# A change to a kernel

A Trainium2 kernel in Tile. Each change is traced through the code before it is run; then its result is given, and at the end why.

## The inputs

From the reference program:

~~~python
kernel_name = 'mk_gps_d4_gnn_r8_b511d7'
~~~

The reference program's inputs, by name, type and shape:

~~~text
x: float32 [512, 768]
src: int32 [8704]
dst: int32 [8704]
edge_attr_256: float32 [8704, 256]
edge_type_3: int32 [8704]
edge_type_4: int32 [8704]
L0_gnn_Wn: float32 [768, 768]
L0_gnn_bn: float32 [768]
L0_gnn_We: float32 [768, 256]
L0_gnn_be: float32 [768]
L0_gnn_W1: float32 [3, 768, 1536]
L0_gnn_b1: float32 [3, 768]
L0_gnn_ln_g: float32 [3, 768]
L0_gnn_ln_b: float32 [3, 768]
L0_gnn_W2: float32 [3, 768, 768]
L0_gnn_b2: float32 [3, 768]
L0_gnn_Wqkv: float32 [2304, 768]
L0_gnn_bqkv: float32 [2304]
L0_gnn_Wo: float32 [768, 768]
L0_gnn_bo: float32 [768]
L0_mix_qkv_w: float32 [2304, 768]
L0_mix_qkv_b: float32 [2304]
L0_mix_proj_w: float32 [768, 768]
L0_mix_proj_b: float32 [768]
L0_mix_rf: float32 [256, 96]
L0_ffn_Ws: float32 [768, 8]
L0_ffn_bs: float32 [8]
L0_ffn_W1: float32 [8, 768, 384]
L0_ffn_b1: float32 [8, 384]
L0_ffn_W2: float32 [8, 384, 768]
L0_ffn_b2: float32 [8, 768]
L1_gnn_W1: float32 [3, 768, 768]
L1_gnn_q1: float32 [768, 4]
L1_gnn_k1: float32 [768, 4]
L1_gnn_b1: float32 [768]
L1_gnn_W2: float32 [3, 768, 768]
L1_gnn_q2: float32 [768, 1]
L1_gnn_k2: float32 [768, 1]
L1_gnn_b2: float32 [768]
L1_mix_W_qkv: float32 [768, 2304]
L1_mix_W_proj: float32 [768, 768]
L1_mix_b_proj: float32 [768]
L1_mix_gamma: float32 [768]
L1_mix_beta: float32 [768]
L1_mix_random_features: float32 [256, 64]
L1_ffn_in_weight: float32 [384, 768]
L1_ffn_in_bias: float32 [384]
L1_ffn_out_weight: float32 [384, 768]
L2_gnn_W1: float32 [4, 768, 768]
L2_gnn_root1: float32 [768, 768]
L2_gnn_b1: float32 [768]
L2_gnn_W2: float32 [4, 768, 768]
L2_gnn_root2: float32 [768, 768]
L2_gnn_b2: float32 [768]
L2_gnn_W3: float32 [4, 768, 768]
L2_gnn_root3: float32 [768, 768]
L2_gnn_b3: float32 [768]
L2_mix_w_qkv: float32 [768, 2304]
L2_mix_w_proj: float32 [768, 768]
L2_mix_b_proj: float32 [768]
L2_ffn_Wg: float32 [768, 8]
L2_ffn_W1: float32 [8, 768, 384]
L2_ffn_b1: float32 [8, 384]
L2_ffn_W2: float32 [8, 384, 768]
L2_ffn_b2: float32 [8, 768]
L3_gnn_W_fc: float32 [64, 64]
L3_gnn_attn_l: float32 [12, 64]
L3_gnn_attn_r: float32 [12, 64]
L3_gnn_W_res: float32 [64, 64]
L3_mix_w_qkv: float32 [768, 2304]
L3_mix_w_proj: float32 [768, 768]
L3_mix_b_proj: float32 [768]
L3_ffn_gate_weight: float32 [16, 768]
L3_ffn_Wg: float32 [16, 3072, 768]
L3_ffn_Wu: float32 [16, 3072, 768]
L3_ffn_Wd: float32 [16, 768, 3072]
L3_ffn_Ws_g: float32 [1536, 768]
L3_ffn_Ws_u: float32 [1536, 768]
L3_ffn_Ws_d: float32 [768, 1536]
~~~

## The kernel

This version passes the check below. Parts that the changes do not touch are left out, as marked.

~~~python
from contextlib import ExitStack, nullcontext
import numpy as np
import concourse.bass as bass
import concourse.tile as tile
from concourse import mybir
from concourse._compat import with_exitstack
from concourse.masks import make_identity
F32 = mybir.dt.float32
BF16 = mybir.dt.bfloat16
F32R = mybir.dt.float32r
I16 = mybir.dt.int16
I32 = mybir.dt.int32
# ... lines 13 to 18 left out
P = 128
N = 512
NT = N // P
D = 768
KC = D // P
HW = 384
# ... lines 25 to 37 left out
HB = P // 2
# ... lines 39 to 66 left out
def _layout(i):
# ... lines 68 to 84 left out
    a["g0_bo"] = np.ascontiguousarray(i["L0_gnn_bo"][None])
# ... lines 86 to 92 left out
    a["m0_wqkv"] = _qkv(i["L0_mix_qkv_w"].T)
    a["m0_wp"] = _blocks(i["L0_mix_proj_w"].T)
    a["m0_bv"] = np.ascontiguousarray(i["L0_mix_qkv_b"][None, 2 * D :])
    a["m0_bp"] = np.ascontiguousarray(i["L0_mix_proj_b"][None])
# ... lines 97 to 112 left out
    a["m1_wp"] = _blocks(i["L1_mix_W_proj"])
    a["m1_bp"] = np.ascontiguousarray(i["L1_mix_b_proj"][None])
# ... lines 115 to 124 left out
    for m, n in (("m2", "L2_mix"), ("m3", "L3_mix")):
        a[m + "_wqkv"] = _blocks(i[n + "_w_qkv"])
        a[m + "_wp"] = _blocks(i[n + "_w_proj"])
        a[m + "_bp"] = np.ascontiguousarray(i[n + "_b_proj"][None])
# ... lines 129 to 142 left out
    at, off = {}, 0
    for n, m in cols.items():
        at[n] = (off, m.shape[1])
# ... lines 146 to 148 left out
class Net:
    def __init__(self, ctx, tc, dram, at, out):
        self.tc, self.nc, self.d, self.at, self.out = tc, tc.nc, dram, at, out
# ... lines 152 to 159 left out
        self.rowp = self.cr.enter_context(tc.tile_pool(name="rowp", bufs=2, side="right"))
# ... lines 161 to 169 left out
        nc.gpsimd.iota(self.io, pattern=[[1, N]], base=0, channel_multiplier=0)
        nc.gpsimd.dma_start(self.x, dram["x"].rearrange("(t p) d -> p t d", p=P))
        nc.gpsimd.dma_start(self.cols, dram["cols"])
# ... lines 173 to 181 stand in the diff
        self.ones = keep.tile([P, P], F32, name="ones")
        nc.gpsimd.memset(self.ones, 1.0)
        self.eps = keep.tile([P, 1], F32, name="eps")
# ... lines 185 to 211 left out
    def col(self, name, k=0, n=1, parts=P):
        o, w = self.at[name]
        assert k + n <= w
        return self.cols[:parts, o + k : o + k + n]
    def copy(self, out, in_):
        self.turn ^= 1
        if self.turn:
            self.nc.vector.tensor_copy(out, in_)
        else:
            self.nc.scalar.copy(out, in_)
    def w(self, ap, pool=None):
        parts, n = ap.shape
        t = (pool or self.wp).tile([P, WB], F32, tag="w", name="w")
        with self.tc.issue_after(self.fed) if self.early else nullcontext():
            i = self.nc.sync.dma_start(t[:parts, :n], ap)
        self.early = max(self.early - 1, 0)
        if self.gate is not None:
# ... lines 229 to 233 left out
        return t
    def wk(self, ap, pool=None):
        return self.w(ap, pool).rearrange("p (k n) -> p k n", k=KC)
    def wr(self, ap, pool=None):
        return self.w(ap, pool).rearrange("p (k n) -> p k n", k=3)
    def row(self, ap, n=D, parts=1):
# ... lines 240 to 253 stand in the diff
        sub(rest, row, out[:n])
        copies[1](mid, rest)
        sub(out[64 : 64 + n], rest, mid)
        copies[2](out[32 : 32 + n], mid)
    @property
    def copies(self):
        return [self.nc.scalar.copy] * 3
    def spread(self, j):
        return self.sel[:, j : j + 1].to_broadcast([96, P])
    def bcast(self, pool, ap, name):
        t = pool.tile([P, D], F32, name=name)
        self.nc.gpsimd.dma_start(t, bass.AP(tensor=ap.tensor, offset=ap.offset, ap=[[0, P], [1, D]]))
        return t
    def fm(self, blocks, xT, done, nbs=None):
        for nb in range(blocks.shape[0]) if nbs is None else nbs:
            ws = [self.wk(blocks[nb, kb]) for kb in range(blocks.shape[1])]
            for f in range(3):
                p = self.ps()
                self.acc(p, [(ws[k // KC][:, k % KC, f * P : (f + 1) * P], xT[k]) for k in range(len(xT))])
                done(nb * 3 + f, p)
    def fm3(self, blocks, ops, done, nbs, pool, bias=None):
        for nb in nbs:
            w = self.wk(blocks[nb, 0])
            for f in range(3):
# ... lines 278 to 281 left out
                rest = pool.tile([P, N], F32, name="rest") if pool else self.rest()
                if bias is None:
                    self.nc.scalar.activation(rest, q, AF.Copy, scale=-1.0 / TIMES)
# ... lines 285 to 300 stand in the diff
            i = self.nc.tensor.matmul(out, a, b, start=n == 0, stop=n == len(pairs) - 1)
        return i
    def narrow(self, w, xs):
        p = self.ps()
        for k in range(KC):
            g = 32 * (k % 4)
            self.nc.tensor.matmul(p[g : g + 32], w[:, k, :], xs[k], start=k < 4, stop=k + 4 >= KC)
# ... lines 308 to 327 left out
    def to_fm_last(self, x, out):
# ... lines 329 to 335 left out
        with self.tc.issue_after(self.scaled):
            for f in (2, 5):
                nc.vector.tensor_copy(out[:, f, :cut], ps[f][:, :cut])
        for f in range(0, KC, 3):
# ... lines 340 to 345 left out
            else:
                with self.tc.issue_after(i.ins):
                    i = nc.scalar.copy(*at)
        return i.ins
    def to_tm(self, xT, done):
        for t in range(NT):
            for nb in range(2):
                p = self.ps()
                for f in range(3):
                    self.tr(p[:, f * P : (f + 1) * P], xT[:, nb * 3 + f, t * P : (t + 1) * P])
                done(t, nb, p[:, :HW])
    def chunks(self, xT):
        return [xT[:, k, :] for k in range(xT.shape[1])]
# ... lines 359 to 372 left out
    def add_x(self, t, nb, p):
        xs = self.x[:, t, nb * HW : (nb + 1) * HW]
        self.nc.vector.tensor_add(xs, xs, p)
    def add_x_stats(self, t, nb, p):
        at = slice(nb * HW, (nb + 1) * HW)
        self.add_x(t, nb, p)
# ... lines 379 to 396 left out
    def edges(self, one, raw, worths):
# ... lines 398 to 403 left out
        for n, terms in enumerate(worths):
            for m, (e, u, v) in enumerate(terms):
                to = add if m else worth[:, n, :]
# ... lines 407 to 410 left out
    def counts(self, AT, EFT, deg, tmp, ones, meanwhile, then):
# ... lines 412 to 416 left out
        with ExitStack() as c:
            one = c.enter_context(tc.tile_pool(name="c_one", bufs=1))
            ep = c.enter_context(tc.tile_pool(name="c_e", bufs=8))
            sp = c.enter_context(tc.tile_pool(name="c_s", bufs=6))
# ... lines 421 to 442 left out
            def digits(k):
# ... lines 444 to 447 left out
                R = dg.tile([P, 3, N], BF16, name="R", bufs=1)
# ... lines 449 to 467 left out
            for j in range(EJ):
# ... lines 469 to 473 left out
                for b in _tiles(j, HB):
# ... lines 475 to 477 left out
                    to = sp.tile([P, 2, HB], BF16, name="to")
# ... lines 479 to 531 left out
    def counts_any(self, AT, EFT):
        nc, tc = self.nc, self.tc
        with ExitStack() as c:
            one = c.enter_context(tc.tile_pool(name="a_one", bufs=1))
            sp = c.enter_context(tc.tile_pool(name="a_s", bufs=1))
# ... lines 537 to 544 left out
            def finish(h, t, n, a1, b1, a0, b0):
# ... lines 546 to 554 left out
                R = res.tile([P, 3, N], I16, name="R")
# ... lines 556 to 560 left out
                nc.vector.scalar_tensor_tensor(b1, b1, 2 * OFF, b0, OP.add, OP.add)
                nc.scalar.copy(R[:, 1, :], b1)
                nc.vector.tensor_sub(a1, A, a1)
                nc.vector.tensor_sub(R[:, 2, :], a1, b1)
# ... lines 565 to 628 left out
    def mix0(self, xnT, checked, held, bv):
        nc, tc, d = self.nc, self.tc, self.d
        scale = 96 ** -0.5
        xs = self.chunks(xnT)
        with ExitStack() as outer, ExitStack() as c:
            attn = outer.enter_context(tc.tile_pool(name="m0_attn", bufs=1)).tile([P, NT, D], F32, name="attn")
            one = c.enter_context(tc.tile_pool(name="m0_one", bufs=1))
            two = c.enter_context(tc.tile_pool(name="m0_two", bufs=2))
# ... lines 637 to 639 left out
            half = one.tile([96, 32], F32, name="half")
            nc.gpsimd.memset(half, -0.5)
            v = one.tile([P, NT, 8, 97], F32, name="v")
# ... lines 643 to 650 stand in the diff
                qk = one.tile([97, 2, 4, N], F32, name="qk")
                for s, b in ((0, "m0_bq"), (1, "m0_bk")):
                    self.heads(d["m0_wqkv"][2 * s + g, 0], xs, qk[:96, s], b, g, scale)
                    sq = []
                    for h in range(4):
                        sq.append(two.tile([96, N], F32, name="sq", bufs=4))
                        nc.scalar.activation(sq[h], qk[:96, s, h, :], AF.Square)
# ... lines 658 to 660 left out
                    for h in range(4):
                        self.copy(qk[96:97, s, h, :], p[32 * h : 32 * h + 1])
                    if g + s == 0:
                        checked()
                for h in range(4):
                    hh = g * 4 + h
                    fk = two.tile([P, NT, 256], F32, name="fk")
                    for u in range(2):
                        p = self.ps()
                        for t in range(2):
                            at = slice((2 * u + t) * P, (2 * u + t + 1) * P)
                            self.acc(p[:, t * 256 : (t + 1) * 256], [(qk[:, 1, h, at], rf)])
                        nc.scalar.activation(fk[:, 2 * u : 2 * u + 2, :], p.rearrange("p (t m) -> p t m", t=2), AF.Exp)
                    fq = two.tile([P, 2, N], F32, name="fq")
                    for m in range(2):
                        p = self.ps()
                        self.acc(p, [(rf[:, m * P : (m + 1) * P], qk[:, 0, h, :])])
# ... lines 678 to 693 left out
                    with ExitStack() as e:
                        for i in loads if hh == 6 else ():
                            e.enter_context(tc.issue_after(i.ins))
# ... lines 697 to 702 left out
            aT = outer.enter_context(tc.tile_pool(name="m0_aT", bufs=1)).tile([P, KC, N], F32, name="aT")
            self.to_fm(attn, aT)
            with tc.issue_after(self.after):
                self.rest_of_mix = self.in_units(aT, xnT)
                next(self.rest_of_mix)
            self.operands(ops, lambda k: (xnT[:, k, :], self.rest(), None))
            for k in range(KC):
# ... lines 710 to 723 stand in the diff
    def heads(self, block, xs, out, b, g, scale):
        w = self.wk(block)
        for i in range(3):
            p = self.ps()
            self.acc(p, [(w[:, k, i * P : (i + 1) * P], xs[k]) for k in range(KC)])
            bias = self.col(b, 3 * g + i)
            for to, at in ((out[:, i, :], slice(0, 96)), (out[32 * i : 32 * i + 32, 3, :], slice(96, P))):
                self.nc.vector.tensor_scalar(to, p[at], bias[at], scale, OP.add, OP.mult)
    def project(self, c, attn, m, done=None, aT=None):
# ... lines 733 to 739 stand in the diff
            one = c.enter_context(tc.tile_pool(name="g0_one", bufs=1))
            parts = one.tile([P, NT, 2, D], F32R, tag="parts", name="parts")
            EFP = self.features(one, EFT, deg)
            def split(t, nb, v):
                at = slice(nb * HW, (nb + 1) * HW)
                nc.scalar.copy(parts[:, t, 0, at], v)
                nc.vector.tensor_sub(parts[:, t, 1, at], v, parts[:, t, 0, at].bitcast(F32))
# ... lines 747 to 754 left out
            for l in range(3):
                slices = self.sliced([d["g0_w1"][l][nb, kb] for kb in range(2) for nb in range(2)])
                ready = [next(slices) for _ in range(2)]
                def product(n, done=None):
                    first = [(0, k) for k in range(KC - 1)] + [(1, k) for k in range(KC - 2)]
                    last = [(0, KC - 1), (1, KC - 2), (1, KC - 1)]
                    for os in ((0, 1), (2,), (3,), (4,), (5,)):
                        ws, tops = [], [self.ps() for _ in os]
                        for _ in os:
                            ready.append(next(slices, None))
                            ws.append(ready.pop(0))
                        def top(pairs):
                            for w, p in zip(ws, tops):
                                for i, k in pairs:
                                    nc.tensor.matmul(p, w[:, i, k], ops[:, i, k, :], start=i + k == 0, stop=i + k == KC)
                        def rest():
                            for o, w in zip(os, ws):
# ... lines 772 to 787 left out
                        if done:
                            done(os[-1])
                product(0)
                def gathered(f):
                    p = self.ps()
                    at = slice(f * P, (f + 1) * P)
                    self.acc(p, [(parts[:, t, i, at], AT[:, t, :]) for t in range(NT) for i in range(2)])
# ... lines 795 to 797 left out
                both = one.tile([P, 2, KC, N], F32, tag="parts", name="both")
                h, hT = both[:, 0].rearrange("p k n -> p (k n)").rearrange("p (t d) -> p t d", t=NT), both[:, 1]
                seconds = []
                def turned(nb):
                    for t in range(NT):
# ... lines 803 to 809 left out
                        else:
                            seconds.append(p[:, :HW])
                    return i.ins
                def done(o):
                    if o == 4:
                        turned(0)
                product(1, done)
# ... lines 817 to 821 left out
                for _ in range(2):
                    with tc.issue_after(last):
                        last = next(self.rest_of_mix)
                for f in range(KC):
                    p = self.ps()
                    for t in range(NT):
                        with tc.issue_after(last):
# ... lines 829 to 831 left out
                self.fm(d["g0_w2"][l], self.chunks(hT),
                        lambda f, p: nc.vector.scalar_tensor_tensor(
                            nodesT[:, f, :], p, self.col("g0_b2", l * KC + f), nodesT[:, f, :], OP.add, OP.add))
                if l < 2:
                    parts = one.tile([P, NT, 2, D], F32R, tag="parts", name="parts")
                    self.operands(ops, lambda k: (nodesT[:, k, :], self.rest(), None))
                    self.to_tm_halves(nodesT, split)
                else:
                    self.to_tm(nodesT, self.add_x)
    def gnn0_any(self, nodesT, xnT, ops, EFT):
        nc, tc, d = self.nc, self.tc, self.d
        with ExitStack() as c:
# ... lines 844 to 859 left out
            self.fm(d["g0_wn"], self.chunks(xnT),
                    lambda f, p: nc.vector.tensor_scalar(nodesT[:, f, :], p, self.col("g0_bn", f), None, OP.add))
            self.to_tm(nodesT, put_nodes)
# ... lines 863 to 876 stand in the diff
                        for t in range(NT):
                            self.tr(p[:, t * P : (t + 1) * P], h[:, t, f * P : (f + 1) * P])
                        nc.scalar.activation(hT[:, f, :], p, AF.Relu, bias=self.col("g0_lb", l * KC + f),
                                             scale=self.col("g0_lg", l * KC + f))
                    self.fm(d["g0_w2"][l], self.chunks(hT),
# ... lines 882 to 885 left out
    def attention0(self, nodesT, bv):
        nc, tc, d = self.nc, self.tc, self.d
        ns = self.chunks(nodesT)
        with ExitStack() as c:
            att = c.enter_context(tc.tile_pool(name="g0_att", bufs=1))
            two = c.enter_context(tc.tile_pool(name="g0_two", bufs=2))
            with tc.issue_after(self.after):
                self.padded(self.wq1, 1, 4)
# ... lines 894 to 901 stand in the diff
                    self.heads(d["g0_wqkv"][2 * s + g, 0], ns, qk[:, s], b, g, scale)
                for h in range(4):
# ... lines 904 to 906 left out
                    for t in range(NT):
                        p = self.ps()
                        self.acc(p, [(qk[:, 0, h, t * P : (t + 1) * P], qk[:, 1, h, :])])
# ... lines 910 to 924 left out
                    if h < 3:
                        self.copy(aT[:96, 3 * g + h, :], p[:96])
# ... lines 927 to 933 stand in the diff
        with ExitStack() as c:
            one = c.enter_context(tc.tile_pool(name=f + "_one", bufs=1))
            two = c.enter_context(tc.tile_pool(name=f + "_two", bufs=2))
# ... lines 937 to 945 left out
            xs = self.chunks(xnT)
            p = self.narrow(wg, xs)
            loT = one.tile([P, N], F32, name="loT")
            if bs is None:
# ... lines 950 to 956 left out
            if fill:
                with tc.issue_after(last):
# ... lines 959 to 972 left out
            with tc.issue_after(last):
                self.acc(p[:, :32], [(self.lower, gf)])
                last = self.acc(p[:, 32:64], [(self.onesb, gf)]).ins
            if fill:
                with tc.issue_after(last):
# ... lines 978 to 989 left out
            which = one.tile([P, NB, 1], F32, name="which")
# ... lines 991 to 993 left out
            nc.vector.tensor_reduce(which, over, AX.X, OP.add)
            rows = one.tile([P, NB], I32, name="rows")
            nc.vector.tensor_scalar(rows, which[:, :, 0], float(P), self.me, OP.mult, OP.add)
            beg = one.tile([P, E], F32, name="beg")
            nc.vector.tensor_sub(beg, end, bl)
            at = one.tile([P, NT, E], F32, name="at")
# ... lines 1000 to 1011 left out
            slot = one.tile([P, NT], I32, name="slot")
            nc.vector.tensor_mul(slot, behind[:, :, 0], left[:, :, 0])
# ... lines 1014 to 1021 left out
            with tc.issue_after(last):
# ... lines 1023 to 1027 left out
            if fill:
                with tc.issue_after(last):
# ... lines 1030 to 1035 left out
            with tc.issue_after(placed):
                nc.vector.tensor_tensor(own, self.io8[:, None, :].to_broadcast([P, NB, E]),
                                        which.to_broadcast([P, NB, E]), OP.is_equal)
            b1 = one.tile([P, NB, 3, E], F32, name="b1")
            nc.vector.tensor_mul(b1, own[:, :, None, :].to_broadcast([P, NB, 3, E]),
                                 self.col(f + "_b1", 0, 3 * E).rearrange("p (e k) -> p k e", e=E)[:, None, :, :]
                                 .to_broadcast([P, NB, 3, E]))
            bias = one.tile([P, NB, 3, 1], F32, name="bias")
            nc.vector.tensor_reduce(bias, b1, AX.X, OP.add)
# ... lines 1045 to 1051 left out
            gT = one.tile([8, N], F32, name="gT")
# ... lines 1053 to 1055 left out
            nc.vector.tensor_copy(gT, p[:8])
# ... lines 1057 to 1064 left out
            diag = one.tile([P, 2, P], F32, name="diag")
            for t in range(2):
                nc.vector.tensor_scalar(diag[:, t, :], self.ident, left[:, 2 + t, :], None, OP.mult)
# ... lines 1068 to 1074 stand in the diff
                return t, nc.gpsimd.indirect_dma_start(
                    out=t, out_offset=None, in_=table.rearrange("e p n -> (e p) n"),
                    in_offset=bass.IndirectOffsetOnAxis(ap=rows[:, i : i + 1], axis=0))
            def gather(i):
                xb = two.tile([P, D], F32, name="xb", bufs=3)
                return xb, nc.gpsimd.indirect_dma_start(
                    out=xb, out_offset=None, in_=there, in_offset=bass.IndirectOffsetOnAxis(ap=who[:, i : i + 1], axis=0))
            W1, W2 = d[f + "_w1"], d[f + "_w2"]
            sent = None
            def send(fn, *args):
                nonlocal sent
                with tc.issue_after(sent) if sent else nullcontext():
# ... lines 1087 to 1132 left out
            for i in range(NA - 1):
# ... lines 1134 to 1138 left out
                after = send(pick, W2, i + 1)
# ... lines 1140 to 1145 left out
                w2 = after
# ... lines 1147 to 1153 left out
            for t in range(NT):
                ys.append(two.tile([P, D], F32, name="yb", bufs=NT))
                i = nc.gpsimd.indirect_dma_start(out=ys[t], out_offset=None, in_=back,
                                                 in_offset=bass.IndirectOffsetOnAxis(ap=slot[:, t : t + 1], axis=0))
# ... lines 1158 to 1218 left out
    def edge_softmax(self, c, qk, qk3, R, H, name):
        nc = self.nc
        one = c.enter_context(self.tc.tile_pool(name=name + "_es1", bufs=1))
        two = c.enter_context(self.tc.tile_pool(name=name + "_es2", bufs=2))
# ... lines 1223 to 1225 left out
        mid = one.tile([2 * R * H, N], BF16, name="mid")
# ... lines 1227 to 1256 left out
    def edge_rows(self, one, two, q, k, k2, top, rows, mid, R, H):
# ... lines 1258 to 1281 left out
        self.parts(rows, p[:n], rest[:n], mid, self.copies, nc.vector.tensor_sub)
    def mix1(self, aT, xnT):
        nc, tc, d = self.nc, self.tc, self.d
        xs = self.chunks(xnT)
        with ExitStack() as c:
            one = c.enter_context(tc.tile_pool(name="m1_one", bufs=1))
            two = c.enter_context(tc.tile_pool(name="m1_two", bufs=2))
# ... lines 1289 to 1295 left out
            def put_v(t, nb, p):
                h = (nb - 4) * 6
                self.copy(v[:, t, h : h + 6, :64], p.rearrange("p (h d) -> p h d", h=6))
            self.tm(d["m1_wqkv"], xs, put_v, nbs=(4, 5))
            for g in range(2):
                ext = one.tile([P, 2, 6, N], F32, name="ext")
                for s in range(2):
# ... lines 1303 to 1308 left out
                    self.fm(d["m1_wqkv"], xs, put, nbs=(2 * s + g,))
# ... lines 1310 to 1339 left out
            self.to_fm(attn, aT)
    def mix1_end(self, c, y, aT):
        nc, d = self.nc, self.d
        one = c.enter_context(self.tc.tile_pool(name="m1_end", bufs=1, side="right"))
        ga = self.bcast(one, d["m1_ga"], "ga")
        be = self.bcast(one, d["m1_be"], "be")
        for t in range(NT):
            nc.gpsimd.tensor_add(self.x[:, t, :], self.x[:, t, :], be)
# ... lines 1348 to 1354 stand in the diff
            nc.gpsimd.tensor_add(self.x[:, t, :], self.x[:, t, :], y[:, t, :])
    def padded(self, wq, l, H):
# ... lines 1357 to 1360 left out
    def fold(self, wq, l, H):
        nc, d = self.nc, self.d
        def products(vt, ps, kb, js, ws):
            for j in js:
                for nb in range(2):
                    for r in range(3):
                        i = nc.tensor.matmul(ps[nb][32 * r : 32 * r + 32, :HW], wq[:, 3 * kb + j, :],
                                             ws[r][:, j, nb * HW : (nb + 1) * HW],
# ... lines 1369 to 1373 left out
        def in_parts(temp):
            vt = temp.tile([96, D], F32, name="vt")
            ps, ws = [], []
            def part(n):
                if n == 0:
                    ps.extend(self.ps() for _ in range(2))
                if n < 2:
                    ws.append([self.wr(d[f"g1_t{l}"][r, n]) for r in range(3)])
                kb = n // 2
                return products(vt, ps, kb, ((0,), (1, 2), (0, 1, 2))[n], ws[kb])
# ... lines 1384 to 1392 left out
    def rgat(self, xT, l, H, V, C, done, between=None):
        nc, tc, d = self.nc, self.tc, self.d
        F, J = D // H, 6 * H
        with ExitStack() as c:
# ... lines 1397 to 1399 left out
            qk = one.tile([P, NT, 3, 2 * H], F32, name="qk")
# ... lines 1401 to 1403 left out
            mp = c.enter_context(tc.tile_pool(name=f"g1_{l}m", bufs=2))
            masks = []
            for r in range(3):
                masks.append(mp.tile([P, NT, N], BF16, name="mask"))
                nc.gpsimd.dma_start(masks[r], self.M16[r])
            most, ready, head, mid = self.edge_softmax(c, qk, qk3, 3, H, f"g1_{l}")
            BUFS = 12 if H == 1 else 10
            pt = c.enter_context(tc.tile_pool(name=f"g1_{l}p", bufs=BUFS))
            p = self.narrow(V, self.chunks(xT))
# ... lines 1413 to 1415 left out
            def side():
                p = self.ps()
                self.acc(p[:J], [(self.fours[:, :J], qkT)])
                nc.scalar.copy(qk.rearrange("p t r h -> p t (r h)"), self.narrow_tm(qkT, J))
                self.parts(qk3, p[:J], qkT[:J], mid, self.copies, nc.vector.tensor_sub)
# ... lines 1421 to 1428 left out
                while len(made) < BUFS:
                    for _ in range(2):
                        made.append(next(tiles))
                    yield
            beside = side()
            for r in range(3):
# ... lines 1435 to 1439 left out
                self.tm(d[f"g1_w{l}"][r], self.chunks(xT), put)
# ... lines 1441 to 1460 left out
            else:
                parts = [(HW, D + 1), (0, HW)]
# ... lines 1463 to 1475 left out
    def gnn1(self, V1, xnT):
        nc, tc, d = self.nc, self.tc, self.d
        with ExitStack() as c:
# ... lines 1479 to 1483 left out
            b1 = self.bcast(one, d["g1_b1"], "bias")
# ... lines 1485 to 1494 left out
            def put(t, o, p, z):
                at = slice(o, o + p.shape[1])
                nc.vector.scalar_tensor_tensor(h[:, t, at], p, z, b1[:, at], OP.mult, OP.add)
# ... lines 1498 to 1514 left out
            b2 = self.bcast(one, d["g1_b2"], "bias")
            for t in range(NT):
                nc.gpsimd.tensor_add(self.x[:, t, :], self.x[:, t, :], b2)
            def put2(t, o, p, z):
                xs = self.x[:, t, o : o + p.shape[1]]
                nc.vector.scalar_tensor_tensor(xs, p, z, xs, OP.mult, OP.add)
            self.rgat(hT, 2, 1, V2, C, put2)
    def ffn1(self):
        nc, tc, d = self.nc, self.tc, self.d
        with tc.tile_pool(name="f1", bufs=1) as one:
# ... lines 1525 to 1534 left out
            for t in range(NT):
                for nb in range(2):
# ... lines 1537 to 1539 left out
                    self.add_x(t, nb, p[:, :HW])
    def mix2(self, xnT, ops):
        nc, tc, d = self.nc, self.tc, self.d
        xs = self.chunks(xnT)
        with ExitStack() as c:
            one = c.enter_context(tc.tile_pool(name="m2_one", bufs=1))
            two = c.enter_context(tc.tile_pool(name="m2_two", bufs=2))
# ... lines 1547 to 1558 left out
            self.tm(d["m2_wqkv"], xs, lambda t, nb, p: elu1(k[:, t, (nb - 2) * HW : (nb - 1) * HW], p), nbs=(2, 3))
            self.tm(d["m2_wqkv"], xs, lambda t, nb, p: self.copy(
                v[:, t, (nb - 4) * 3 : (nb - 3) * 3, :P], p.rearrange("p (f d) -> p f d", f=3)), nbs=(4, 5))
            def put_q(f, p, q):
                e = two.tile([P, N], F32, name="e")
                nc.vector.scalar_tensor_tensor(qT[:, f, :], p, 1.0 + 1.0 / TIMES, q, OP.mult, OP.add)
                nc.vector.tensor_scalar(e, qT[:, f, :], 0.0, None, OP.min)
# ... lines 1566 to 1571 stand in the diff
                p = self.ps()
                self.acc(p[:, : P + 1], [(k[:, t, f * P : (f + 1) * P], v[:, t, f, :]) for t in range(NT)])
                for a in range(2):
# ... lines 1575 to 1585 left out
            self.project(c, attn, "m2", aT=k.rearrange("p t d -> p (t d)").rearrange("p (f n) -> p f n", f=KC))
# ... lines 1587 to 1593 left out
    def operands(self, ops, source):
        nc, tc, begun = self.nc, self.tc, []
        for k in range(KC + 2):
            if k < KC:
# ... lines 1598 to 1600 left out
                begun.append((low, i))
            if k > 1:
                top, x, dif = (ops[:, i, k - 2, :] for i in range(3))
                with tc.issue_after(begun[min(k - 1, KC - 1)][1]):
                    nc.scalar.activation(x, begun[k - 2][0], AF.Copy, scale=TIMES)
                with tc.issue_after(turned) if turned else nullcontext():
                    nc.vector.tensor_sub(dif, top.bitcast(F32), x.bitcast(F32))
        return turned
    def rest(self):
        return self.rowp.tile([P, N], F32, tag="row", name="low")
# ... lines 1611 to 1619 left out
    def sliced(self, blocks):
        w = self.wk(blocks[0])
        for i in range(len(blocks)):
            for f in range(3):
                yield self.thirds(w, f)
                if f == 0 and i + 1 < len(blocks):
                    after = self.wk(blocks[i + 1])
            w = after
    def to_tm_halves(self, xT, done, halves=range(2)):
        for nb in halves:
            for t in range(NT):
                p = self.ps()
                for f in range(3):
                    self.tr(p[:, f * P : (f + 1) * P], xT[:, nb * 3 + f, t * P : (t + 1) * P])
                done(t, nb, p[:, :HW])
    def gnn2_small(self, xn, xnT, ops):
        nc, tc, d = self.nc, self.tc, self.d
        with ExitStack() as c:
# ... lines 1638 to 1640 left out
            parts = one.tile([P, NT, 2, D], F32R, name="parts")
# ... lines 1642 to 1646 left out
            def split(t, nb, v):
                at = slice(nb * HW, (nb + 1) * HW)
                nc.scalar.copy(parts[:, t, 0, at], v)
                nc.vector.tensor_sub(parts[:, t, 1, at], v, parts[:, t, 0, at].bitcast(F32))
            for l in range(3):
# ... lines 1652 to 1655 left out
                def product(n):
                    def part(o, w, pairs):
                        for i, k in pairs:
# ... lines 1659 to 1673 left out
                    for os in ((0, 1), (2,), (3,), (4,), (5,)):
                        ws = []
# ... lines 1676 to 1717 left out
    def gnn2_any(self, xn, xnT):
        nc, tc, d = self.nc, self.tc, self.d
        with ExitStack() as c:
            one = c.enter_context(tc.tile_pool(name="g2_one", bufs=1))
            two = c.enter_context(tc.tile_pool(name="g2_two", bufs=2))
# ... lines 1723 to 1727 left out
            for l in range(3):
                outs = [self.ps() for _ in range(KC)]
                def product(blocks, xT, first, last):
                    for nb in range(2):
                        w = self.wk(blocks[nb, 0])
                        for f in range(3):
                            for k in range(KC):
                                nc.tensor.matmul(outs[nb * 3 + f], w[:, k, f * P : (f + 1) * P], xT[:, k, :],
                                                 start=first and k == 0, stop=last and k == KC - 1)
                def gather(r):
                    aT = two.tile([P, KC, N], F32, name="aT", bufs=1)
                    for f in range(KC):
# ... lines 1740 to 1742 left out
                        nc.vector.tensor_mul(aT[:, f, :], inv[:, r, :], p)
                    return aT
# ... lines 1745 to 1762 left out
    def last_two(self, xn, xnT, out, V):
        nc, tc, d = self.nc, self.tc, self.d
        there = self.dp.tile([N, D], F32, name="f3_there")
        xs = self.chunks(xnT)
        with ExitStack() as c:
            one = c.enter_context(tc.tile_pool(name="m3_one", bufs=1))
            two = c.enter_context(tc.tile_pool(name="m3_two", bufs=2))
# ... lines 1770 to 1772 left out
            qk = one.tile([P, 2, KC, N], F32, name="qk")
# ... lines 1774 to 1777 left out
            def put(f, p):
                a, f = divmod(f, KC)
                if a == 2:
                    nc.vector.tensor_mul(qk[:, 0, f, :], qk[:, 0, f, :], p)
                else:
                    nc.scalar.activation(qk[:, a, f, :], p, AF.Identity, accum_out=s[:, 0, a, f : f + 1])
# ... lines 1784 to 1787 left out
            self.fm(d["m3_wqkv"], xs, put, nbs=(0, 1, 2, 3))
# ... lines 1789 to 1795 left out
            for f in range(KC):
                q, k = qk[:, 0, f, :], qk[:, 1, f, :]
                nc.scalar.activation(k, k, AF.Copy, scale=rn[:, 1, f : f + 1])
                nc.vector.scalar_tensor_tensor(q, q, f0[:, f : f + 1], k, OP.mult, OP.mult)
                nc.gpsimd.tensor_mul(q, q, k)
# ... lines 1801 to 1813 stand in the diff
                if over:
                    while len(ready) <= t:
                        u = len(ready)
                        self.norm1(self.x, out, u)
                        nc.gpsimd.dma_start(there[u * P : (u + 1) * P, :], out[:, u, :])
                        ready.append(t)
            assert over
        return there
    def fold3(self, one):
        nc, d = self.nc, self.d
        H = 12
# ... lines 1825 to 1839 left out
    def gnn3(self, c, xnT, V):
        nc, tc, d = self.nc, self.tc, self.d
        H, E = 12, 64
        one = c.enter_context(tc.tile_pool(name="g3_one", bufs=1))
        two = c.enter_context(tc.tile_pool(name="g3_two", bufs=2))
# ... lines 1845 to 1858 left out
        qk = one.tile([P, NT, 1, 2 * H], F32, name="qk")
        qk3 = one.tile([96, N], BF16, name="qk3")
        nc.gpsimd.memset(qk3, 0.0)
        most, ready, head, mid = self.edge_softmax(c, qk, qk3, 1, H, "g3")
        pt = c.enter_context(tc.tile_pool(name="g3_pt", bufs=10))
        p = self.narrow(V, self.chunks(xnT))
        nc.scalar.copy(qkT, p)
        for t in range(NT):
# ... lines 1867 to 1873 left out
            if t == 0:
                q = self.ps()
                self.acc(q[: 2 * H], [(self.fours[:, : 2 * H], qkT)])
                nc.scalar.copy(qk[:, :, 0, :], self.narrow_tm(qkT, 2 * H))
                self.parts(qk3, q[: 2 * H], qkT[: 2 * H], mid, self.copies, nc.vector.tensor_sub)
# ... lines 1879 to 1897 left out
        def add(at, ag):
            xs = self.x[:, :, at]
            nc.vector.scalar_tensor_tensor(xs, ag, 0.0, xs, OP.max, OP.add)
        held, sums = None, None
        for h in range(H):
            ws = []
# ... lines 1904 to 1911 left out
        after = gather(H - 1, held)
# ... lines 1913 to 1915 left out
    def ffn3(self, xnT, gate, there, turned):
        nc, tc, d = self.nc, self.tc, self.d
        NX, CAP = 16, 64
        with ExitStack() as c:
            late = c.enter_context(tc.tile_pool(name="f3_late", bufs=2))
            two = c.enter_context(tc.tile_pool(name="f3_two", bufs=2))
            one = c.enter_context(tc.tile_pool(name="f3_one", bufs=1))
            tail = c.enter_context(tc.tile_pool(name="f3_m", bufs=2))
            sp = c.enter_context(tc.tile_pool(name="f3_s", bufs=5))
# ... lines 1925 to 1938 left out
            above = one.tile([P, NT, NX], F32, name="above")
            counted = one.tile([P, 2, NT, 3], F32, name="counted")
            nc.gpsimd.memset(counted, 0.0)
            before = one.tile([P, P], BF16, name="before")
# ... lines 1943 to 2091 left out
            for q in range(1, 8):
                i = 8 * (q - 1)
                beside[i].append((rank, 2 * q))
                beside[i + 1].append((rank, 2 * q + 1))
                beside[i + 2] += [(choose, q), (fetch, q)]
                beside[i + 5].append((turn, q))
            for q in range(8):
                beside[8 * q + 4].append((way, q))
                if q < 7:
                    for t in range(NT):
                        beside[8 * q + 8 + t].append((back, q, t))
# ... lines 2103 to 2112 left out
            with tc.issue_after(last.ins):
                last = shared(0, 0)
            choose(0)
            with tc.issue_after(last.ins):
                last = shared(0, 1, lambda: fetch(0))
            with tc.issue_after(last.ins):
# ... lines 2119 to 2122 left out
            for i, (q, n) in enumerate(steps):
# ... lines 2124 to 2127 left out
                ws = up_w(*steps[i + 1]) if i + 1 < len(steps) else None
                wd = down_w(q, n)
                after = up(*steps[i + 1], ws) if i + 1 < len(steps) else None
                down(q, n, held, wd, po)
                held = after
# ... lines 2133 to 2141 left out
def tile_net(ctx, tc, dram, at, out, only=ALL):
    net = Net(ctx, tc, dram, at, out)
    nc = tc.nc
    def normed(pool):
        xn = pool.tile([P, NT, D], F32, name="xn")
        xnT = pool.tile([P, KC, N], F32, name="xnT")
        net.norm(net.x, xn)
        net.to_fm(xn, xnT)
        return xn, xnT
    with ExitStack() as ck, ExitStack() as c0:
# ... lines 2152 to 2158 left out
        with tc.tile_pool(name="L0", bufs=1) as pool:
            right = ExitStack()
            xn = right.enter_context(tc.tile_pool(name="L0n", bufs=1, side="right")).tile([P, NT, D], F32, name="xn")
            xnT = pool.tile([P, KC, N], F32, name="xnT")
# ... lines 2163 to 2169 stand in the diff
                        nc.vector.bn_stats(net.stats[:, t, h, :], net.x[:, t, h * HW : (h + 1) * HW])
                    mv, r = net.norm_from(net.stats, t)
                    nc.scalar.activation(xn[:, t, :], net.x[:, t, :], AF.Identity, bias=mv, scale=r)
            checked = net.counts(AT, EFT, deg, tmp, ones, meanwhile(), lambda: net.to_fm(xn, xnT))
# ... lines 2174 to 2185 stand in the diff
        net.attention0(nodesT, bv0)
    with tc.tile_pool(name="L1", bufs=1) as pool, ExitStack() as keep:
        right = keep.enter_context(tc.tile_pool(name="L1n", bufs=1, side="right"))
        xn = right.tile([P, NT, D], F32, name="xn")
        xnT = pool.tile([P, KC, N], F32, name="xnT")
        in_parts, turn = net.fold(net.wq1, 1, 4)
        vt, part = in_parts(right)
        net.moe("f0", AF.Gelu, xn, xnT, net.gate_of(right, "f0_wg"), "f0_bs", fill=part)
        right = keep.enter_context(tc.tile_pool(name="L1a", bufs=1, side="right"))
        aT = right.tile([P, KC, N], F32, name="aT")
        V1 = pool.tile([P, KC, 32], F32, name="V1")
        nc.gpsimd.memset(V1, 0.0)
        net.to_fm(xn, xnT)
        turn(V1, vt)
        net.mix1(aT, xnT)
        with ExitStack() as e:
            net.mix1_end(e, xn, aT)
        keep.close()
        net.gnn1(V1, xnT)
    if "ffn1" in only:
        net.ffn1()
    with tc.tile_pool(name="L2", bufs=1) as pool:
        xn, xnT = normed(pool)
        ops = pool.tile([P, 3, KC, N], F32R, name="ops")
        if "mix2" in only:
            net.mix2(xnT, ops)
        if "gnn2" in only:
            net.gnn2(xn, xnT, ops)
    with tc.tile_pool(name="f3_x", bufs=1) as last:
        xnT = last.tile([P, KC, N], F32, name="xnT")
        gate = net.gate_of(last, "f3_gw")
        with tc.tile_pool(name="f3_n", bufs=1) as p2:
            xn = p2.tile([P, NT, D], F32, name="xn")
            V, folded = net.fold3(p2)
            net.moe("f2", AF.Silu, xn, xnT, net.gate_of(p2, "f2_wg"), later=folded, known=True)
            there = net.last_two(xn, xnT, xn, V)
            turned = net.to_fm_last(xn, xnT)
        net.ffn3(xnT, gate, there, turned)
def build(arrays, at, only=ALL):
# ... lines 2225 to 2227 left out
    for name, a in arrays.items():
        maps[f"in_{name}_dram"] = a
        dram[name] = nc.dram_tensor(f"in_{name}_dram", a.shape, mybir.dt.from_np(a.dtype), kind="ExternalInput").ap()
# ... lines 2231 to 2236 left out
    arrays, at = _layout({k: np.asarray(v) for k, v in inputs.items()})
# ... lines 2238 to 2240 left out
~~~

## The check

Each version is built for the chip and then run in the instruction-level simulator with its race detector on. The run must end, and the outputs must be finite and agree with the reference within bounds. A version can fail by a data race, a semaphore race, a deadlock, NaN or inf, wrong values, a read of memory that it has not written, or a refusal by the build. The simulator fills memory that was never written with NaN and refuses most reads of bytes that still belong to an earlier tile. Tile gives a tile its slot at its first write; tiles of one tag take their slots in the order in which the code first writes them, while other ready work may be reordered; a deadlock over slots is found when the kernel is built.

## Change 1, to the kernel above

~~~diff
--- before.py
+++ after.py
@@ -173,9 +173,6 @@
         self.ident = keep.tile([P, P], F32, name="ident")
         make_identity(nc, self.ident)
         self.sel = keep.tile([96, 32], BF16, name="sel")
-        self.bias3 = self.rowp.tile([96, 2, D], BF16, name="bias3", bufs=1)
-        nc.gpsimd.memset(self.bias3, 0.0)
-        self.which = 0
         self.fours = keep.tile([P, 32], F32, name="fours")
         for i in range(4):
             nc.gpsimd.tensor_copy(self.fours[32 * i : 32 * i + 32, :], self.ident[32 * i : 32 * i + 32, 32 * i : 32 * i + 32])
@@ -240,14 +237,15 @@
         t = self.rowp.tile([8, D], F32, tag="row", name="row")
         self.nc.gpsimd.dma_start(t[:parts, :n], ap)
         return t
-    def bias(self, ap, n=D, copies=None, sub=None):
-        t = self.row(ap, n)
-        mid = self.rowp.tile([1, D], BF16, name="mid", bufs=1)
-        self.which ^= 1
-        out = self.bias3[:, self.which, :n]
-        self.parts(out, t[:1, :n], t[:1, :n], mid[:, :n], copies or [self.nc.gpsimd.tensor_copy] * 3,
-                   sub or self.nc.gpsimd.tensor_sub)
-        return out
+    def wide(self, ap):
+        t = self.rowp.tile([P, D], F32, tag="wide", name="wide", bufs=1)
+        self.nc.gpsimd.dma_start(t, bass.AP(tensor=ap.tensor, offset=ap.offset, ap=[[0, P], [1, D]]))
+        return t
+    def add_rows(self, to, *names):
+        for n in names:
+            b = self.wide(self.d[n])
+            for t in range(NT):
+                self.nc.gpsimd.tensor_add(to[:, t, :], to[:, t, :], b)
     def parts(self, out, row, rest, mid, copies, sub):
         n = row.shape[0]
         copies[0](out[:n], row)
@@ -285,16 +283,12 @@
                 else:
                     self.nc.scalar.activation(rest, q, AF.Identity, scale=-1.0 / TIMES, bias=self.col(bias, nb * 3 + f))
                 done(nb * 3 + f, p, rest)
-    def tm(self, blocks, xT, done, bias=None, nbs=None, bias_at=0):
+    def tm(self, blocks, xT, done, nbs=None):
         for nb in range(blocks.shape[0]) if nbs is None else nbs:
             ws = [self.wk(blocks[nb, kb]) for kb in range(blocks.shape[1])]
             for t in range(NT):
                 p = self.ps()
-                pairs = [(xT[k][:, t * P : (t + 1) * P], ws[k // KC][:, k % KC, :]) for k in range(len(xT))]
-                if bias is not None:
-                    o = nb * HW - bias_at
-                    pairs.append((self.spread(0), bias[:, o : o + HW]))
-                self.acc(p[:, :HW], pairs)
+                self.acc(p[:, :HW], [(xT[k][:, t * P : (t + 1) * P], ws[k // KC][:, k % KC, :]) for k in range(len(xT))])
                 done(t, nb, p[:, :HW])
     def acc(self, out, pairs):
         for n, (a, b) in enumerate(pairs):
@@ -643,8 +637,11 @@
             nc.gpsimd.memset(v[:, :, :, 96:97], 1.0)
             def put_v(t, nb, p):
                 h = (nb - 4) * 4
-                self.copy(v[:, t, h : h + 4, :96], p.rearrange("p (h d) -> p h d", h=4))
-            self.tm(d["m0_wqkv"], xs, put_v, bv, nbs=(4, 5), bias_at=2 * D)
+                nc.vector.tensor_add(v[:, t, h : h + 4, :96], p.rearrange("p (h d) -> p h d", h=4),
+                                     bv[:, h * 96 : (h + 4) * 96].rearrange("p (h d) -> p h d", h=4))
+            self.tm(d["m0_wqkv"], xs, put_v, nbs=(4, 5))
+            with tc.issue_after(self.after):
+                self.add_rows(self.x, "m0_bp", "g0_bo")
             for g in range(2):
                 if g:
                     loads, (self.wrong,) = nc.values_load_multi_w_load_instructions(self.big[:1], min_val=0, max_val=1)
@@ -710,14 +707,12 @@
                 nc.gpsimd.tensor_copy(xnT[:, k, :], aT[:, k, :])
         return ops
     def in_units(self, aT, later, first=0):
-        bias = self.bias(self.d["m0_bp"])
         for n in range(first, 8):
             nb, t = divmod(n, 4)
             if n < 2 or n % 2 == 0:
                 w = self.wk(self.d["m0_wp"][nb, 0])
             p = self.ps()
-            i = self.acc(p[:, :HW], [(aT[:, k, t * P : (t + 1) * P], w[:, k, :]) for k in range(KC)]
-                         + [(self.spread(0), bias[:, nb * HW : (nb + 1) * HW])])
+            i = self.acc(p[:, :HW], [(aT[:, k, t * P : (t + 1) * P], w[:, k, :]) for k in range(KC)])
             self.add_x(t, nb, p[:, :HW])
             aT = later
             yield i.ins
@@ -733,7 +728,7 @@
         if aT is None:
             aT = c.enter_context(self.tc.tile_pool(name=m + "_aT", bufs=1)).tile([P, KC, N], F32, name="aT")
         self.to_fm(attn, aT)
-        self.tm(self.d[m + "_wp"], self.chunks(aT), done or self.add_x, self.bias(self.d[m + "_bp"]))
+        self.tm(self.d[m + "_wp"], self.chunks(aT), done or self.add_x)
     def gnn0(self, nodesT, xnT, ops, AT, EFT, deg):
         nc, tc, d = self.nc, self.tc, self.d
         with ExitStack() as c:
@@ -863,14 +858,15 @@
             with tc.tile_pool(name="g0_l", bufs=1) as lp:
                 for l in range(3):
                     h = lp.tile([P, NT, D], F32, name="h")
+                    b1 = self.bcast(lp, d["g0_b1"][l : l + 1], "b1")
                     aggT = hT = xnT
                     for f in range(KC):
                         p = self.ps()
                         self.acc(p, [(nodes[:, t, f * P : (f + 1) * P], AT[:, t, :]) for t in range(NT)])
                         nc.vector.tensor_add(aggT[:, f, :], EFP[:, f, :], p)
                     self.tm(d["g0_w1"][l], self.chunks(nodesT) + self.chunks(aggT),
-                            lambda t, nb, p: self.copy(h[:, t, nb * HW : (nb + 1) * HW], p),
-                            self.bias(d["g0_b1"][l : l + 1]))
+                            lambda t, nb, p: nc.vector.tensor_add(h[:, t, nb * HW : (nb + 1) * HW], p,
+                                                                  b1[:, nb * HW : (nb + 1) * HW]))
                     self.norm(h, h)
                     for f in range(KC):
                         p = self.ps()
@@ -894,8 +890,8 @@
             masks = self.masks(c.enter_context(tc.tile_pool(name="mk", bufs=2)))
             v = att.tile([P, NT, D], F32, name="v")
             aT = att.tile([P, KC, N], F32, name="aT")
-            self.tm(d["g0_wqkv"], ns, lambda t, nb, p: self.copy(v[:, t, (nb - 4) * HW : (nb - 3) * HW], p),
-                    bv, nbs=(4, 5), bias_at=2 * D)
+            self.tm(d["g0_wqkv"], ns, lambda t, nb, p: nc.vector.tensor_add(
+                v[:, t, (nb - 4) * HW : (nb - 3) * HW], p, bv[:, (nb - 4) * HW : (nb - 3) * HW]), nbs=(4, 5))
             for g in range(2):
                 qk = att.tile([96, 2, 4, N], F32, name="qk")
                 for s, b, scale in ((0, "g0_bq", 96 ** -0.5), (1, "g0_bk", 1.0)):
@@ -927,7 +923,7 @@
                     else:
                         for i in range(3):
                             self.copy(aT[96:, 3 * g + i, :], p[32 * i : 32 * i + 32])
-            self.tm(d["g0_wo"], self.chunks(aT), self.add_x, self.bias(d["g0_bo"]))
+            self.tm(d["g0_wo"], self.chunks(aT), self.add_x)
     def moe(self, f, act, xn, xnT, wg, bs=None, fill=None, later=None, known=False):
         nc, tc, d = self.nc, self.tc, self.d
         E, NA, NB = 8, 9, NT + 7
@@ -1068,7 +1064,7 @@
             b2 = self.row(d[f + "_b2"], parts=8)
             def second_bias(t, nb):
                 p = self.ps()
-                self.acc(p[:, :HW], [(gT[:, t * P : (t + 1) * P], b2[:, nb * HW : (nb + 1) * HW])])
+                self.acc(p[:, :HW], [(gT[:, t * P : (t + 1) * P], b2[:8, nb * HW : (nb + 1) * HW])])
                 self.add_x(t, nb, p[:, :HW])
             def pick(table, i):
                 t = self.wp.tile([P, WB], F32, tag="w", name="w") if i < NA else two.tile([P, WB], F32, name="wm")
@@ -1348,7 +1344,8 @@
         def put_y(t, nb, p):
             at = slice(nb * HW, (nb + 1) * HW)
             nc.vector.tensor_add(y[:, t, at], y[:, t, at], p)
-        self.tm(d["m1_wp"], self.chunks(aT), put_y, self.bias(d["m1_bp"]))
+        self.add_rows(y, "m1_bp")
+        self.tm(d["m1_wp"], self.chunks(aT), put_y)
         self.norm(y, y)
         for t in range(NT):
             nc.vector.tensor_mul(y[:, t, :], y[:, t, :], ga)
@@ -1566,6 +1563,7 @@
                 nc.scalar.activation(e, e, AF.Exp)
                 nc.vector.scalar_tensor_tensor(qT[:, f, :], qT[:, f, :], 0.0, e, OP.max, OP.add)
             self.fm3(d["m2_wqkv"], ops, put_q, (0, 1), two)
+            self.add_rows(self.x, "m2_bp")
             kv = one.tile([P, KC, P + 2], F32, name="kv")
             nc.gpsimd.memset(kv, 0.0)
             for f in range(KC):
@@ -1801,13 +1799,12 @@
             self.fm(d["m3_wqkv"], xs, put, nbs=(4, 5))
             ws = [self.wk(d["m3_wp"][nb, 0]) for nb in range(2)]
             with tc.issue_after(self.picked):
-                bias = self.bias(d["m3_bp"])
+                self.add_rows(self.x, "m3_bp")
             ready = []
             for t in range(NT):
                 for nb in range(2):
                     p = self.ps()[:, :HW]
-                    self.acc(p, [(qk[:, 0, k, t * P : (t + 1) * P], ws[nb][:, k, :]) for k in range(KC)]
-                             + [(self.spread(0), bias[:, nb * HW : (nb + 1) * HW])])
+                    self.acc(p, [(qk[:, 0, k, t * P : (t + 1) * P], ws[nb][:, k, :]) for k in range(KC)])
                     self.add_x(t, nb, p)
                     for _ in range(2):
                         over = next(beside, True)
@@ -2163,7 +2160,7 @@
             bv = []
             def meanwhile():
                 net.constants()
-                bv.append(net.bias(net.d["m0_bv"], D, net.copies, nc.vector.tensor_sub))
+                bv.append(net.wide(net.d["m0_bv"]))
                 for t in range(NT):
                     yield
                     for h in range(2):
@@ -2174,12 +2171,9 @@
             right.close()
             nodesT = ck.enter_context(tc.tile_pool(name="L0k", bufs=1, side="right")).tile([P, KC, N], F32, name="nodesT")
             ops = net.mix0(xnT, checked, c0, bv[0])
-            bv0 = net.bias(net.d["g0_bv"])
-            slot = net.which
+            bv0 = net.wide(net.d["g0_bv"])
             with tc.If(net.wrong > 0) as cmp:
                 net.gnn0_any(nodesT, xnT, ops, EFT)
-                net.which = 1 - slot
-                net.bias(net.d["g0_bv"])
             with cmp.Else():
                 net.gnn0(nodesT, xnT, ops, AT, EFT, deg)
         c0.close()
~~~

### Trace

1. The hunks, in order.
   - Init: `bias3` (rowp, [96, 2, D] BF16, bufs=1), its memset and `which` go.
   - `bias` goes, with tag `mid` (rowp). `wide` adds tag `wide` (rowp, [P, D] F32, bufs=1). `add_rows` adds a row to four [P, D] slices on GpSimd.
   - `tm` loses `bias` and `bias_at`.
   - mix0: `put_v` adds `bv` on VectorE. `add_rows(self.x, "m0_bp", "g0_bo")` follows under `issue_after(self.after)`.
   - `in_units` and `project` lose the bias pair.
   - gnn0_any: `b1` in pool `g0_l`, added when `h` is written.
   - attention0: `v` gets `bv` by VectorE, and the g0_bo pair goes.
   - moe: `b2[:8, ...]`.
   - mix1_end: `add_rows(y, "m1_bp")`. mix2: `add_rows(self.x, "m2_bp")`. last_two: `add_rows(self.x, "m3_bp")`.
   - Driver: `bv` and `bv0` come from `wide`, and the rebuild inside the If goes.

2. Space in rowp. `bias3` took 2·768·2 = 3072 bytes per partition and `mid` took 768·2 = 1536. `wide` takes 768·4 = 3072. The pool shrinks by 1536 bytes. Tag `row` keeps [8, D] and [P, N], so its maximum stays 3072 bytes.

3. Does `wide` read the right bytes? The source is `ap=[[0, P], [1, D]]` at `ap.offset`: partition step 0, 128 copies of 768 contiguous floats. The Trainium skill lets a DMA source repeat; only a repeated destination is a hazard. `m0_bp`, `g0_bo`, `m1_bp`, `m2_bp` and `m3_bp` are laid out with `[None]`, so each is one row of D. `m0_bv` is `[None, 2 * D :]`, also 768 long. The `g0_bv` layout line is left out; the old `row` call used it as a [1, D] source. The destination has 128 partitions and no dtype cast is visible.

4. Does the one `wide` slot deadlock? First writes in code order are m0_bv (in `meanwhile`), m0_bp, g0_bo, g0_bv, m1_bp, m2_bp, m3_bp.
   - m0_bv is last read by `put_v` at nb=5, t=3, traced before the first `add_rows`.
   - m0_bp is read by four GpSimd adds, then g0_bo takes the slot and is read by four more.
   - g0_bv enters after mix0 and is read in attention0 (`tm` with nbs 4, 5), before m1_bp.
   No tile is read after its successor's first write, and no instruction of a holder depends on the successor. No cycle arises from the slot.

5. Could the NoSync edge to `self.after` close a cycle? Its assignment is in lines left out. The same attribute is used later in mix0 and in attention0. The edge goes to an instruction already traced, and the m0_bp DMA waits only on `put_v`, also traced earlier. Whether the attribute is set this early is not printed, so nothing printed shows a failure.

6. `put_v` in mix0. For nb=4, h=0: `bv[:, 0:384]` viewed as 4×96, `p` 384 columns as 4×96, output `v[:, t, 0:4, :96]`. For nb=5, h=4: `bv[:, 384:768]`, output heads 4 to 7. Shapes agree. Only one tensor input is in PSUM, within the Trainium skill's PSUM page limit of one for VectorE. Column 96 stays 1.0 from the memset. The old `bias_at=2 * D` with nb=4 gave o = 4·384 − 1536 = 0, the same slice.

7. Does adding to `self.x` early change a reader? In layer 0, `bn_stats` and the Identity activation read `net.x` in `meanwhile`. The GpSimd writes to x are traced later, so Tile orders them behind those reads. mix0 and gnn0 compute from `xnT` and `nodesT`, and the printed accesses to x there are `add_x`, which only adds. Both branches then reach attention0. m0_bp is added once whichever branch consumes the remaining units, since `add_rows` sits before the If. g0_bo was once per column half over all t; it is now once per t over the full width. Totals match.

8. Is `bv0` still valid after the If? The DMA is traced before `tc.If`, and the printed branch code has no `wide` call: gnn0_any uses `bcast` in its own pool. The old code rewrote the row inside one branch; the new one need not. In attention0 nb=4 reads `bv[:, 0:384]` and nb=5 reads `bv[:, 384:768]`, output halves 0 and 1 of `v`. This closes.

9. gnn0_any. `b1` adds 3072 bytes to `g0_l`; with the 1536 saved in rowp the scope grows by 1536. The total cannot be formed from the printed lines. `bcast` takes row l through the offset of `d["g0_b1"][l : l + 1]`. With bufs=1, the tile of l=1 waits on the l=0 adds, which do not depend on it. The adds read one PSUM and one SBUF operand, before `self.norm(h, h)`.

10. `in_units` now ends its accumulation group at the last of six pairs; `acc` sets `stop` by `len(pairs)`, so the flags follow. The same holds in `tm`, and in last_two with KC = 6. The generator still yields `i.ins` for its eight units.

11. mix1_end. y is the `xn` tile, fully written by moe before. The order is y + m1_bp, then `put_y` adds p, then `self.norm(y, y)`. The sum is y + b + p as before. GpSimd writes, then VectorE reads and writes the same tile; Tile places the semaphores. Both operands are in SBUF, as the engine requires.

12. mix2: `xn, xnT = normed(pool)` reads x before, and mix2 works from `xnT` and `ops`; adding m2_bp before `project` gives the same x at its end. gnn2 takes `xn`, not x.

13. last_two: m3_bp is added before the t loop. `self.norm1(self.x, out, u)` is traced in that loop, after these adds, so it reads a biased x for every t. gnn3 through `xs = self.x[:, :, at]` only accumulates. `issue_after(self.picked)` wrapped the GpSimd work of `bias` before and wraps the GpSimd work now.

14. Could consecutive GpSimd adds read stale rows? The skill's warning concerns partitions that a different Q7 core wrote. Here core k adds its own 16 partitions each time, Tile places the waits between adds to the same slice of x, and the row comes by DMA under a Tile wait.

15. Leftovers: no printed call of `self.bias`, `bias=` on `tm`, `which` or `bias3` remains. The positional bias in the `tm` calls is gone, so `nbs` is never given a bias by position. `b2[:8]` equals the full [8, D] tile against `gT` with 8 partitions, the same operand.

16. Rounding: the three-part BF16 row is replaced by an fp32 add of the same value, so differences stay at fp32 rounding.

17. Forecast: no failure follows from the printed lines. The riskiest new access is the `wide` slot carried across the If with a single buffer; it closes because `bv0 = net.wide(net.d["g0_bv"])` precedes both branches and the next `wide` is in mix1_end. What stays open is the unseen setting of `self.after` and the space of gnn0_any.

Verdict before the run: it passes the check (chance of passing: 82 in 100).

### Result

The version passed the check. It also gave the right result on a Trainium2 chip.

## Why change 1 passed

A near version deadlocked:

~~~text
DeadlockException: Deadlock detected!
Tile low_5528 (needed by I-1908, BassTileConditionalBlock from kernel.py::2175) is waiting for a slot of tag 'row' of pool 'rowp' (bufs=2); only 1 of that tag's slots is held (by wide_1906), but this control-flow block can't start until as many are free as its body uses.
If the tiles on a line above must be live at the same time, raise bufs= for their tag or give some of them another tag.
  line 2232, in kernel: nc, maps = build(arrays, at)
  line 2226, in build: with tile.TileContext(nc) as tc:
~~~

From that version to this one:

~~~diff
--- before.py
+++ after.py
@@ -235,9 +235,9 @@
         return self.w(ap, pool).rearrange("p (k n) -> p k n", k=3)
     def row(self, ap, n=D, parts=1):
-        t = self.rowp.tile([P, D], F32, tag="row", name="row")
+        t = self.rowp.tile([8, D], F32, tag="row", name="row")
         self.nc.gpsimd.dma_start(t[:parts, :n], ap)
         return t
     def wide(self, ap):
-        t = self.rowp.tile([P, D], F32, tag="row", name="wide")
+        t = self.rowp.tile([P, D], F32, tag="wide", name="wide", bufs=1)
         self.nc.gpsimd.dma_start(t, bass.AP(tensor=ap.tensor, offset=ap.offset, ap=[[0, P], [1, D]]))
         return t
~~~

The place most easily broken is the row held across the conditional. `bv0 = net.wide(net.d["g0_bv"])` is first written before `with tc.If(net.wrong > 0) as cmp:` and read afterwards in `attention0`, so its slot stays occupied while the block runs. Inside the block, `self.rest()` allocates `low` tiles with `tag="row"` from `rowp`, which has bufs=2.

The near version gave `wide` the tag `row`. Its message states the rule: the block "can't start until as many are free as its body uses", and one `row` slot was held by `wide_1906`. Its body evidently needs both slots. The holder is released only by reads after the block, so neither side can proceed. The message names `low_5528` as the waiting tile.

In this version `wide` has `tag="wide", name="wide", bufs=1`. The held row takes nothing from `row`, and the printed code of both branches makes no `wide` tile, so the block needs no slot of the held tag. The `[8, D]` shape in `row` plays no part: like `[P, D]` it takes 3072 bytes per partition, and `low`, [P, N] F32, takes 2048, so the slot size of the tag stays 3072 bytes.

The trace in hindsight. The forecast was right. Steps 4 and 8 decided it: step 4 walked the single `wide` slot and step 8 found no `wide` call in the printed branches. Neither stated the rule that, as the message puts it, the block can't start until as many of tag `row`'s slots are free as its body uses, nor that `low` uses tag `row`, so the separating tag was used without being named as the protection.

Step 2 holds on a recount: 3072 + 1536 = 4608 bytes go and 3072 come, so the pool shrinks by 1536 bytes. 

Steps 3, 5 and 9 rested on left-out lines: the `g0_bv` layout, the setting of `self.after`, and the space of `gnn0_any`. The pass settles those for this build.

To carry over. When a tile is written before a Tile conditional, not used inside it and read after it, check that its tag leaves as many free slots as the body uses of that tag, including helper tiles such as `low` that share the tag.
